# A change to a kernel

A Trainium2 kernel in raw Bass. Each change is traced through the code before it is run; then its result is given, and at the end why.

## The inputs

From the reference program:

~~~python
kernel_name = 'mk_seq_postln_d1_jaxref_r8_5bcde5'
_drawn_inputs = setup_inputs
def setup_inputs(seed: int=0):
    np.random.seed(seed)
    _w = jnp.asarray
    def _L0_attn_setup():
        import jax, jax.numpy as jnp
        import numpy as np
        HEADS = 64
        DIM_HEAD = 64
        SCALE = DIM_HEAD ** (-0.5)
        EPS = 1e-06
        key = jax.random.key(seed)
        ks = jax.random.split(key, 6)
        b, s, dim = (2, 512, 128)
        inner = HEADS * DIM_HEAD
        std = 0.02
        return {'x': jax.random.normal(ks[0], (b, s, dim), dtype=jnp.float32), 'Wq': jax.random.normal(ks[1], (dim, inner), dtype=jnp.float32) * std, 'Wk': jax.random.normal(ks[2], (dim, inner), dtype=jnp.float32) * std, 'Wv': jax.random.normal(ks[3], (dim, inner), dtype=jnp.float32) * std, 'Wo': jax.random.normal(ks[4], (inner, dim), dtype=jnp.float32) * std, 'bo': jnp.zeros((dim,), dtype=jnp.float32)}
    _L0_attn_in = _L0_attn_setup()
    def _L0_ffn_setup():
        import jax, jax.numpy as jnp
        import numpy as np
        BLOCK = 16
        _GRID = jnp.array([0.0, 0.5, 1.0, 1.5, 2.0, 3.0, 4.0, 6.0], dtype=jnp.float32)
        _MID = jnp.array([0.25, 0.75, 1.25, 1.75, 2.5, 3.5, 5.0], dtype=jnp.float32)
        def fp4_quant_dequant(x):
            shape = x.shape
            xb = x.reshape(shape[:-1] + (shape[-1] // BLOCK, BLOCK))
            scale = jnp.max(jnp.abs(xb), axis=-1, keepdims=True) / 6.0
            scale = jnp.maximum(scale, jnp.float32(1e-12))
            xn = xb / scale
            idx = jnp.searchsorted(_MID, jnp.abs(xn))
            q = _GRID[idx] * jnp.sign(xn) * scale
            return q.reshape(shape)
        def fp4_linear(x, w):
            xq = fp4_quant_dequant(x)
            wq = fp4_quant_dequant(w)
            return jnp.einsum('bsk,nk->bsn', xq, wq)
        key = jax.random.key(seed)
        k1, k2, k3, k4 = jax.random.split(key, 4)
        H, I = (128, 352)
        x = jax.random.normal(k1, (4, 512, H), dtype=jnp.float32)
        w_gate = jax.random.normal(k2, (I, H), dtype=jnp.float32) * 0.02
        w_up = jax.random.normal(k3, (I, H), dtype=jnp.float32) * 0.02
        w_down = jax.random.normal(k4, (H, I), dtype=jnp.float32) * 0.02
        return {'x': x, 'w_gate': w_gate, 'w_up': w_up, 'w_down': w_down}
    _L0_ffn_in = _L0_ffn_setup()
    _d = {'L0_attn_x': _L0_attn_in['x'], 'L0_attn_Wq': _L0_attn_in['Wq'], 'L0_attn_Wk': _L0_attn_in['Wk'], 'L0_attn_Wv': _L0_attn_in['Wv'], 'L0_attn_Wo': _L0_attn_in['Wo'], 'L0_attn_bo': _L0_attn_in['bo'], 'L0_ffn_w_gate': _L0_ffn_in['w_gate'], 'L0_ffn_w_up': _L0_ffn_in['w_up'], 'L0_ffn_w_down': _L0_ffn_in['w_down']}
    _x0 = _d['L0_attn_x']
    _d['L0_attn_x'] = jax.random.normal(jax.random.fold_in(jax.random.key(seed), 1), (32, 256, 128), dtype=_x0.dtype)
    del _x0
    return _d
def setup_inputs(seed=0):
    import zlib
    import numpy as np
    out = dict(_drawn_inputs(seed))
    spreads = {'L0_attn_bo': (0.0, 0.1)}
    factors = {'L0_attn_Wk': 5.071, 'L0_ffn_w_gate': 5.777, 'L0_ffn_w_up': 5.683, 'L0_ffn_w_down': 5.703}
    for name, (base, spread) in spreads.items():
        noise = np.random.default_rng([zlib.crc32(name.encode()), seed]).standard_normal(out[name].shape)
        drawn = base * np.exp(spread * noise) if base else spread * noise
        out[name] = jnp.asarray(drawn.astype(out[name].dtype))
    for name, factor in factors.items():
        out[name] = (out[name] * factor).astype(out[name].dtype)
    return out
~~~

## The kernel

This version passes the check below. Parts that the changes do not touch are left out, as marked.

~~~python
from contextlib import ExitStack
from dataclasses import dataclass
import concourse.bass as bass
from concourse import mybir
F32 = mybir.dt.float32
BF16 = mybir.dt.bfloat16
I32 = mybir.dt.int32
ALU = mybir.AluOpType
ACT = mybir.ActivationFunctionType
AX = mybir.AxisListType
P = 128
DIM = 128
HEADS = 64
DH = 64
HALF = DH // 2
T = 128
S = T // 2
VW = HALF + 1
PW = 2 * VW
VS = 36
FFN = 352
BLK = 16
EPS_NORM = 1e-6
EPS_LN = 1e-5
SCALE = DH ** -0.5
EC = 8
NC = HALF // EC
G = 8
NG = S // G
SLOTS = 3
QR = 2
SB = 4
NK = S // SB
OR = 2
EB = 4
NE = HALF // EB
NR = 4
GU_BANK = 2 * (SLOTS - 1)
WP = 88
DOWN = [(0, 128), (128, 128), (256, 96)]
USES = ([("v", c) for c in range(NC)] + [("k", c) for c in range(NC)]
        + [u for c in range(NC) for u in (("q", c), ("out", 2 * c), ("out", 2 * c + 1))])
SLOT = {u: i % SLOTS for i, u in enumerate(USES)}
WO_PARTS = [(0, 7), (7, 14), (14, 20), (20, 26), (26, 32)]
MAGIC = 1.5 * 2.0 ** 22
MAGIC_STEP = 0.75 * 2.0 ** 22
BELOW_ONE = 1.0 - 2.0 ** -23
@dataclass
class Turn:
# ... lines 50 to 52 left out
    def live(self, back):
        return 0 <= self.n - back < self.tiles
    def is_(self, n):
        return self.n == n
    @property
    def o(self): return self.n - 1
    @property
    def m(self): return self.n - 2
    @property
    def b(self): return self.n - 3
    @property
    def e(self): return self.n - 4
    @property
    def more(self): return self.live(-1)
    @property
    def front(self): return self.live(0)
    @property
    def attend(self): return self.live(1)
    @property
    def mid(self): return self.live(2)
    @property
    def back(self): return self.live(3)
    @property
    def end(self): return self.live(4)
def attention_ffn(nc, x, wq, wk, wv, wo, bo, w_gate, w_up, w_down, out):
    NT = x.shape[0] * x.shape[1] // T
# ... lines 79 to 81 left out
    with ctx:
        def sb(name, shape, dt=F32):
            return ctx.enter_context(nc.sbuf_tensor(name, shape, dt))
        def sem(name):
            return ctx.enter_context(nc.semaphore(name))
# ... lines 87 to 102 left out
        x_in = sb("x_in", [T, DIM])
        x_res = sb("x_res", [T, DIM])
        bo_b = sb("bo_b", [P, DIM])
        ident = sb("ident", [P, P])
        both = sb("both", [P, P])
        warm = sb("warm", [P, 1])
        consts = sb("consts", [P, 5])
        r1, x1, xm, xq = (sb(v, [T, DIM]) for v in ("r1", "x1", "xm", "xq"))
        xqT = sb("xqT", [P, T])
        xsc = sb("xsc", [T, 2, DIM // BLK])
        sig, h = (sb(v, [T, FFN]) for v in ("sig", "h"))
        hsc = sb("hsc", [T, 2, FFN // BLK])
        hqT = sb("hqT", [P, 3, T])
        x1b = [sb(f"x1b{i}", [T, DIM]) for i in range(2)]
        r2, y_out = (sb(v, [T, DIM]) for v in ("r2", "y_out"))
        st1, st2 = sb("st1", [T, 6]), sb("st2", [T, 6])
        mv1, mv2 = sb("mv1", [T, 2]), sb("mv2", [T, 2])
        ve1, rs1, ve2, rs2 = (sb(v, [T, 1]) for v in ("ve1", "rs1", "ve2", "rs2"))
        ps = ctx.enter_context(nc.psum_tensor("ps", [P, 8, 512], F32))
        TB0, TB1 = ps[:, 2 * SLOTS, :], ps[:, 2 * SLOTS + 1, :]
        DN = TB1[:, 3 * T:3 * T + DIM]
        H = TB1[:, 0:FFN]
        Y = TB0[:, 0:DIM]
        def slot_cols(u):
            k = 2 * SLOT[u]
            return ps[:, k:k + 2, :].rearrange("p b (e t) -> p (b e) t", t=P)
# ... lines 129 to 153 left out
        s_tree = sem("s_tree")
        s_ksps, s_ks = sem("s_ksps"), sem("s_ks")
        s_vhi, s_qhi, s_qlo = sem("s_vhi"), sem("s_qhi"), sem("s_qlo")
        s_vswap, s_qbd = sem("s_vswap"), sem("s_qbd")
        s_qstay, s_qstay_p = sem("s_qstay_act"), sem("s_qstay_pool")
        s_nrm, s_rec = sem("s_nrm"), sem("s_rec")
        s_ohi, s_olo, s_oswap = sem("s_ohi"), sem("s_olo"), sem("s_oswap")
        (s_xres, s_xb, s_y, s_r1, s_st1, s_agg1, s_ve1, s_rs1, s_x1, s_xmax, s_xsc, s_xrs, s_xn, s_xm, s_xk, s_xt, s_xs,
         s_xq, s_xqps, s_xqT, s_gate, s_up, s_sig, s_gs, s_h) = (sem(f"s_{v}") for v in (
             "xres xb y r1 st1 agg1 ve1 rs1 x1 xmax xsc xrs xn xm xk xt xs xq xqps xqT gate up sig gs h").split())
        (s_hmax, s_hsc, s_hrs, s_hn, s_hm, s_hk, s_ht, s_hs, s_hq, s_hps, s_hqT, s_dn, s_x1b, s_r2, s_st2, s_agg2,
         s_ve2, s_rs2, s_yo, s_store) = (sem(f"s_{v}") for v in (
             "hmax hsc hrs hn hm hk ht hs hq hps hqT dn x1b r2 st2 agg2 ve2 rs2 yo store").split())
        PER = {"k": NC - 1, "v": NC, "q": NC, "out": NG}
        def slot_read(it, u):
            kind, c = u
            if u == ("k", 0):
                return s_kfirst, it + 1
            return s_read[kind], (it - 1 if kind == "out" else it) * PER[kind] + (c if kind == "k" else c + 1)
# ... lines 173 to 186 left out
        def run_tiles(iteration):
            for n in range(NT + 4):
                iteration(Turn(n, n % 2, NT))
        block = ctx.enter_context(nc.Block())
        @block.sync
        def _(sp):
            gu = gu_raw.rearrange("p (g q k) -> p g q k", g=2, k=DIM)
            sp.dma_start(x_in[:, :], x_t[0:T, :]).then_inc(s_x, 16)
            for g, w in enumerate((w_gate, w_up)):
                sp.dma_start(gu[0:WP, g], w.rearrange("(q p) k -> p q k", p=WP)).then_inc(s_fload, 16)
            for k, w in (("v", wv), ("k", wk), ("q", wq)):
                sp.dma_start(stage[k], w).then_inc(s_wload[k], 16)
            for j in range(2):
                sp.dma_start(stage["o"][j * HEADS:(j + 1) * HEADS, :],
                             wo.rearrange("(i j e) n -> j i (e n)", j=2, e=HALF)[j]).then_inc(s_wload["o"], 16)
            sp.dma_start(dn_raw, w_down).then_inc(s_dload, 16)
            sp.dma_start(bo_b[:, :], bo.partition_broadcast(P)).then_inc(s_store, 16)
            sp.wait_ge(s_xps, 1)
            sp.dma_start(x_in[:, :], x_t[T:2 * T, :]).then_inc(s_x, 16)
            osw = swap[0:64, 0:2 * S * HALF].rearrange("p (l f r) -> p l f r", l=2, f=NE)
            vsw = swap[64:128, :].rearrange("p (l e) -> p l e", l=2)
            o4 = [o[:, :].rearrange("p (l f b r) -> p l b f r", l=2, f=NE, b=2) for o in o_st]
            v4 = [v[:, :].rearrange("p (l b e) -> p l b e", l=2, b=2) for v in v_st]
            def move(blocks4, stage_, done, count, step):
                dst, src = ((stage_, blocks4[64:128, :, 0]), (blocks4[64:128, :, 0], blocks4[0:64, :, 1]),
                            (blocks4[0:64, :, 1], stage_))[step]
                if count:
                    sp.wait_ge(done, count)
                sp.dma_start(dst, src).then_inc(done, 16)
            def q_move(l, par):
                e = (1 - par) * HALF
                sp.dma_start(qbd[par * 64:par * 64 + 64, l, :, par, e:e + HALF, :].rearrange("p k e s -> p k (e s)"),
                             qnat[e * 2:e * 2 + 64, l, par].rearrange("p k e s -> p k (e s)")).then_inc(s_qbd, 16)
            def iteration(t):
                if t.mid:
                    groups, om = ((t.m + 1) * NG), [(t.m * 48 + 16 * i) for i in range(3)]
                    sp.wait_ge(s_ohi, groups)
                    sp.wait_ge(s_olo, groups)
                    move(o4[t.par], osw, s_oswap, om[0], 0)
                if t.attend:
                    sp.wait_ge(s_qlo, (t.n * NC))
                    q_move(1, 0)
                    q_move(1, 1)
                if t.front:
                    vm, chunks = [(t.n * 48 + 16 * i) for i in range(3)], ((t.n + 1) * NC)
                    sp.wait_ge(s_vhi, chunks)
                    sp.wait_ge(s_read["v"], chunks)
                    move(v4[t.par], vsw, s_vswap, vm[0], 0)
                if t.mid:
                    move(o4[t.par], osw, s_oswap, om[1], 1)
                if t.front:
                    move(v4[t.par], vsw, s_vswap, vm[1], 1)
                if t.mid:
                    move(o4[t.par], osw, s_oswap, om[2], 2)
                if t.live(-2):
                    sp.wait_ge(s_xps, t.n + 2)
                    sp.dma_start(x_in[:, :], x_t[bass.ts(t.n + 2, T), :]).then_inc(s_x, 16)
                if t.mid:
                    if t.back:
                        sp.wait_ge(s_r1, t.b + 1)
                    sp.dma_start(x_res[:, :], x_t[bass.ts(t.m, T), :]).then_inc(s_xres, 16)
                if t.front:
                    move(v4[t.par], vsw, s_vswap, vm[2], 2)
                if t.end:
                    sp.wait_ge(s_yo, t.e + 1)
                    sp.dma_start(out_t[bass.ts(t.e, T), :], y_out[:, :]).then_inc(s_store, 16)
                if t.front:
                    if t.attend:
                        sp.wait_ge(s_done["out"], ((t.o + 1) * NG))
                    else:
                        sp.wait_ge(s_clear, 2)
                    sp.wait_ge(s_qhi, ((t.n + 1) * NC))
                    q_move(0, 0)
                    q_move(0, 1)
            run_tiles(iteration)
            sp.wait_ge(s_store, 16 * (NT + 1))
        @block.tensor
        def _(pe):
# ... lines 265 to 273 left out
            def transpose_down_weights():
                pe.wait_ge(s_wquant, 2)
                for c, (k0, kn) in enumerate(DOWN):
                    last = nc.tensor.transpose(TB1[0:kn, c * DIM:(c + 1) * DIM], dn_q[:, k0:k0 + kn], ident[:, :])
                last.then_inc(s_wT, 1)
            def three(dst, lhs, rhs):
                nc.tensor.matmul(dst, lhs(0), rhs(0), start=True, stop=False)
                nc.tensor.matmul(dst, lhs(0), rhs(1), start=False, stop=False)
                return nc.tensor.matmul(dst, lhs(1), rhs(0), start=False, stop=True)
# ... lines 283 to 371 left out
            def iteration(t):
                project(t, "v", 0)
                project(t, "v", 1)
                if t.is_(0):
                    pe.wait_ge(s_ffnw, 1)
                project(t, "v", 2)
                project(t, "v", 3)
                x_transpose(t)
                project(t, "k", 0)
                project(t, "k", 1)
                project(t, "k", 2)
                h_transpose(t)
                project(t, "k", 3)
                if t.is_(1):
                    transpose_down_weights()
                down(t)
                project(t, "q", 0)
                out_group(t, 0)
                k_sum(t)
                out_group(t, 1)
                xq_transpose(t)
                gate_up(t)
                project(t, "q", 1)
                out_group(t, 2)
                out_group(t, 3)
                project(t, "q", 2)
                out_group(t, 4)
                out_group(t, 5)
                wo_part(t, 0)
                wo_part(t, 1)
                project(t, "q", 3)
                out_group(t, 6)
                wo_part(t, 2)
                out_group(t, 7)
                wo_part(t, 3)
                wo_part(t, 4)
            run_tiles(iteration)
        @block.scalar
        def _(act):
            act.wait_ge(s_consts, 1)
            nc.scalar.activation(warm[:, :], consts[:, 1:2], ACT.Sigmoid)
            act.wait_ge(s_xps, 1)
            nc.scalar.copy(xT[0][:, 0, :], TB1[:, 0:T]).then_inc(s_xhi, 1)
            def weight_hi(k):
                act.wait_ge(s_wload[k], 16)
                nc.scalar.activation(wmat[k][:, 0].rearrange("p e (h m) -> p e h m", h=2), split_src[k], ACT.Copy,
                                     scale=SCALE if k == "q" else 1.0).then_inc(s_whi[k], 1)
            weight_hi("v")
            weight_hi("k")
            act.wait_ge(s_wT, 1)
            nc.scalar.copy(w_gu[:, :].rearrange("p (g n) -> p g n", g=2),
                           ps[:, GU_BANK:GU_BANK + 2, 0:FFN]).then_inc(s_ffnw, 1)
            weight_hi("q")
            def weight_o_hi():
                act.wait_ge(s_wload["o"], 32)
                nc.scalar.copy(w_o[:, 0, :], stage["o"]).then_inc(s_whi["o"], 1)
            def down_weights():
                act.wait_ge(s_wT, 2)
                for c, (k0, kn) in enumerate(DOWN):
                    last = nc.scalar.copy(w_dn[0:kn, c, :], TB1[0:kn, c * DIM:(c + 1) * DIM])
                last.then_inc(s_ffnw, 1)
            def v_hi(t, c):
                if not t.front:
                    return
                if c == 0 and t.is_(0):
                    act.wait_ge(s_clear, 1)
                if c == 0 and t.is_(1):
                    act.wait_ge(s_clear, 3)
                act.wait_ge(s_done["v"], t.n * NC + c + 1)
                dst = vst[t.par][:, 0].rearrange("p b s e -> p (b s) e")[:, :, c * EC:(c + 1) * EC]
                nc.scalar.copy(dst, slot_cols(("v", c)).rearrange("p e t -> p t e")).then_inc(s_vhi, 1)
            def x_hi(t):
                if t.more:
                    act.wait_ge(s_xps, t.n + 2)
                    nc.scalar.copy(xT[1 - t.par][:, 0, :], TB0[:, 0:T]).then_inc(s_xhi, 1)
            def k_first(t):
                if t.front:
                    act.wait_ge(s_done["k"], t.n * NC + 1)
                    if t.attend:
                        act.wait_ge(s_ksps, t.n)
                    nc.scalar.activation(k_acc[:, :].rearrange("p (e t) -> p e t", t=T), slot_cols(("k", 0)),
                                         ACT.Relu).then_inc(s_kfirst, 1)
            def q_stay(t, l, a):
                if not t.attend:
                    return
                if t.is_(1):
                    act.wait_ge(s_clear, 2)
                else:
                    act.wait_ge(s_done["out"], t.o * NG)
                act.wait_ge(s_qlo if l else s_qhi, t.n * NC)
                rows, e = slice(a * 64, a * 64 + 64), a * HALF
                nc.scalar.copy(qbd[rows, l, :, a, e:e + HALF, :].rearrange("p k e s -> p k (e s)"),
                               qnat[rows, l, a].rearrange("p k e s -> p k (e s)")).then_inc(s_qstay, 1)
            def hq_copy(t):
                if t.end:
                    act.wait_ge(s_hps, t.e + 1)
                    for i, (k0, kn) in enumerate(DOWN):
                        last = nc.scalar.copy(hqT[0:kn, i, :], TB1[0:kn, i * T:(i + 1) * T])
                    last.then_inc(s_hqT, 1)
            def k_sums(t):
                if t.front:
                    act.wait_ge(s_ksps, t.n + 1)
                    nc.scalar.copy(ks[:, :], TB0[:, 0:T]).then_inc(s_ks, 1)
            def x1_keep(t):
                if t.back:
                    act.wait_ge(s_x1, t.b + 1)
                    nc.scalar.copy(x1b[1 - t.par][:, :], x1[:, :]).then_inc(s_x1b, 1)
            def xq_copy(t):
                if t.back:
                    act.wait_ge(s_xqps, t.b + 1)
                    nc.scalar.copy(xqT[:, :], TB1[:, 0:T]).then_inc(s_xqT, 1)
            def q_hi(t, c):
                if not t.front:
                    return
                if c == 0 and t.attend:
                    act.wait_ge(s_qbd, t.n * 64)
                act.wait_ge(s_read["q"], t.n * NC + c + 1)
                src = q32[:, c % QR, :].rearrange("p (e a k s) -> p a k e s", a=2, k=NK, s=SB)
                for a in range(2):
                    last = nc.scalar.copy(qnat[:, 0, a, :, c * EC:(c + 1) * EC, :], src[:, a])
                last.then_inc(s_qhi, 1)
            def sigmoid(t):
                if t.back:
                    if t.end:
                        act.wait_ge(s_hs, t.e + 1)
                    act.wait_ge(s_gate, t.b + 1)
                    nc.scalar.activation(sig[:, :], TB0[:, 0:FFN], ACT.Sigmoid).then_inc(s_sig, 1)
            def h_step(t):
                if t.back:
                    act.wait_ge(s_hm, t.b + 1)
                    nc.scalar.activation(sig[:, :], sig[:, :], ACT.Identity, bias=consts[:, 3:4],
                                         scale=MAGIC_STEP).then_inc(s_hk, 1)
            def o_hi(t, g):
                if not t.attend:
                    return
                if g == 0 and t.is_(2):
                    act.wait_ge(s_wlo["o"], 1)
                if g == 0 and t.back:
                    act.wait_ge(s_y, t.b + 1)
                act.wait_ge(s_read["out"], t.o * NG + g + 1)
                src = o32[:, g % OR, :].rearrange("p (s b f e) -> p b f s e", b=2, f=NE, e=EB)
                for a in range(2):
                    last = nc.scalar.copy(ost[1 - t.par][:, 0, :, a, g * G:(g + 1) * G, :], src[:, a])
                last.then_inc(s_ohi, 1)
            def iteration(t):
                v_hi(t, 0)
                v_hi(t, 1)
                v_hi(t, 2)
                v_hi(t, 3)
                x_hi(t)
                k_first(t)
                if t.is_(0):
                    weight_o_hi()
                q_stay(t, 1, 0)
                hq_copy(t)
                q_stay(t, 0, 1)
                q_stay(t, 0, 0)
                k_sums(t)
                if t.is_(1):
                    down_weights()
                x1_keep(t)
                xq_copy(t)
                q_hi(t, 0)
                sigmoid(t)
                o_hi(t, 0)
                o_hi(t, 1)
                q_hi(t, 1)
                o_hi(t, 2)
                o_hi(t, 3)
                q_hi(t, 2)
                o_hi(t, 4)
                o_hi(t, 5)
                q_hi(t, 3)
                o_hi(t, 6)
                h_step(t)
                o_hi(t, 7)
            run_tiles(iteration)
        def blocks(a):
            return a.rearrange("p (b k) -> p b k", k=BLK)
        def per_block(a, like):
            return a.unsqueeze(2).to_broadcast([like.shape[0], like.shape[1] // BLK, BLK])
        @block.vector
        def _(dve):
            nc.vector.memset(consts[:, 0:1], -0.5)
            nc.vector.memset(consts[:, 2:3], 4.0)
            nc.vector.memset(consts[:, 3:4], MAGIC)
            nc.vector.memset(consts[:, 4:5], 1.0)
            nc.vector.memset(consts[:, 1:2], EPS_LN).then_inc(s_consts, 1)
            steps = [0]
            def link(ins):
                steps[0] += 1
                ins.then_inc(s_wstep, 1)
                dve.wait_ge(s_wstep, steps[0])
            dve.wait_ge(s_consts, 1)
            def quantise(raw, q, np_):
                nb, w = raw.shape[1] // BLK, raw.shape[1]
                raw, q, sc, rs = raw[0:np_], q[0:np_], w_sc[0:np_, 0:nb], w_sc[0:np_, 64:64 + nb]
                link(nc.vector.tensor_reduce(sc, blocks(raw), AX.X, ALU.max, apply_absolute_value=True))
                link(nc.vector.tensor_scalar(sc, sc, 1.0 / 6.0, 1e-12, ALU.mult, ALU.max))
                link(nc.vector.reciprocal(rs, sc))
                link(nc.vector.scalar_tensor_tensor(out=blocks(raw), in0=blocks(raw), scalar=BELOW_ONE,
                                                    in1=per_block(rs, raw), op0=ALU.mult, op1=ALU.mult))
                link(nc.vector.tensor_tensor(q.bitcast(I32), raw.bitcast(I32),
                                             consts[0:np_, 2:3].bitcast(I32).to_broadcast([np_, w]), ALU.bitwise_and))
                link(nc.vector.scalar_tensor_tensor(out=q, in0=q, scalar=MAGIC_STEP,
                                                    in1=consts[0:np_, 3:4].to_broadcast([np_, w]), op0=ALU.mult, op1=ALU.add))
                link(nc.vector.tensor_tensor(raw, q, raw, ALU.add))
                link(nc.vector.tensor_tensor(q, raw, q, ALU.subtract))
                nc.vector.tensor_tensor(blocks(q), blocks(q), per_block(sc, raw), ALU.mult).then_inc(s_wquant, 1)
            dve.wait_ge(s_fload, 32)
            quantise(gu_raw, gu_q, WP)
            dve.wait_ge(s_xhi, 1)
            nc.vector.tensor_tensor(xT[0][:, 1, :], TB1[:, 0:T], xT[0][:, 0, :], ALU.subtract).then_inc(s_xlo, 1)
            for k in "vkq":
                dve.wait_ge(s_whi[k], 1)
                for hh in range(2):
                    hi, lo = (wmat[k][:, l].rearrange("p e (h m) -> p e h m", h=2)[:, :, hh] for l in range(2))
                    if k == "q":
                        last = nc.vector.scalar_tensor_tensor(out=lo, in0=split_src["q"][:, :, hh], scalar=SCALE, in1=hi,
                                                              op0=ALU.mult, op1=ALU.subtract)
                    else:
                        last = nc.vector.tensor_tensor(lo, split_src[k][:, :, hh], hi, ALU.subtract)
                last.then_inc(s_wlo[k], 1)
            def down_quantise():
                dve.wait_ge(s_dload, 16)
                dve.wait_ge(s_wquant, 1)
                quantise(dn_raw, dn_q, P)
            def k_add(t, c):
                if not t.front:
                    return
                dve.wait_ge(s_done["k"], t.n * NC + c + 1)
                if c == 1:
                    dve.wait_ge(s_kfirst, t.n + 1)
                else:
                    dve.wait_ge(s_read["k"], t.n * PER["k"] + c - 1)
                acc = k_acc[:, :]
                nc.vector.scalar_tensor_tensor(out=acc, in0=slot_cols(("k", c)).rearrange("p e t -> p (e t)"), scalar=0.0,
                                               in1=acc, op0=ALU.max, op1=ALU.add).then_inc(s_read["k"], 1)
            def k_fold(t, i):
                if not t.front:
                    return
                if i:
                    dve.wait_ge(s_tree, t.n * 3 + i)
                else:
                    dve.wait_ge(s_read["k"], (t.n + 1) * PER["k"])
                w = EC * T >> (i + 1)
                nc.vector.tensor_tensor(k_acc[:, 0:w], k_acc[:, 0:w], k_acc[:, w:2 * w], ALU.add).then_inc(s_tree, 1)
            def v_lo(t, c):
                if not t.front:
                    return
                dve.wait_ge(s_vhi, t.n * NC + c + 1)
                hi, lo = (vst[t.par][:, l].rearrange("p b s e -> p (b s) e")[:, :, c * EC:(c + 1) * EC] for l in range(2))
                nc.vector.tensor_tensor(lo, slot_cols(("v", c)).rearrange("p e t -> p t e"), hi,
                                        ALU.subtract).then_inc(s_read["v"], 1)
            def x_lo(t):
                if t.more:
                    dve.wait_ge(s_xhi, t.n + 2)
                    nc.vector.tensor_tensor(xT[1 - t.par][:, 1, :], TB0[:, 0:T], xT[1 - t.par][:, 0, :],
                                            ALU.subtract).then_inc(s_xlo, 1)
            def q_scale(t, c):
                if not t.front:
                    return
                if c == 0:
                    dve.wait_ge(s_ks, t.n + 1)
                dve.wait_ge(s_done["q"], t.n * NC + c + 1)
                if not (t.is_(0) and c < QR):
                    dve.wait_ge(s_qlo, t.n * NC + c + 1 - QR)
                nc.vector.scalar_tensor_tensor(
                    out=q32[:, c % QR, :].rearrange("p (e t) -> p e t", t=T), in0=slot_cols(("q", c)), scalar=0.0,
                    in1=ks[:, :].unsqueeze(1).to_broadcast([P, EC, T]), op0=ALU.max, op1=ALU.mult
                ).then_inc(s_read["q"], 1)
            def norm_o(t, g):
                if t.attend:
                    dve.wait_ge(s_done["out"], t.o * NG + g + 1)
                    nc.vector.tensor_scalar(nrm[:, g % NR, :], slot_cols(("out", g))[:, :, HALF], EPS_NORM, None,
                                            ALU.add).then_inc(s_nrm, 1)
            def recip(t, g, count):
                if t.attend:
                    dve.wait_ge(s_nrm, t.o * NG + g + count)
                    r = slice(g % NR, g % NR + count)
                    nc.vector.reciprocal(rec[:, r, :], nrm[:, r, :]).then_inc(s_rec, count)
            def scale_o(t, g):
                if not t.attend:
                    return
                i = t.o * NG + g + 1
                dve.wait_ge(s_rec, i)
                if not (t.is_(1) and g < OR):
                    dve.wait_ge(s_olo, i - OR)
                nc.vector.tensor_tensor(
                    o32[:, g % OR, :].rearrange("p (s b e) -> p s b e", b=2, e=HALF),
                    slot_cols(("out", g))[:, :, 0:PW].rearrange("p s (b e) -> p s b e", b=2)[:, :, :, 0:HALF],
                    rec[:, g % NR, :].unsqueeze(2).unsqueeze(3).to_broadcast([P, G, 2, HALF]),
                    ALU.mult).then_inc(s_read["out"], 1)
            def top_bits(dst, src, out_sem):
                nc.vector.tensor_tensor(dst.bitcast(I32), src.bitcast(I32),
                                        consts[:, 2:3].bitcast(I32).to_broadcast([P, src.shape[1]]),
                                        ALU.bitwise_and).then_inc(out_sem, 1)
            def normalise(dst, src, sc, out_sem):
                nc.vector.scalar_tensor_tensor(out=blocks(dst), in0=blocks(src), scalar=BELOW_ONE,
                                               in1=per_block(sc, src), op0=ALU.mult, op1=ALU.mult).then_inc(out_sem, 1)
            def residual_1(t):
                if t.back:
                    dve.wait_ge(s_xb, t.b + 1)
                    dve.wait_ge(s_y, t.b + 1)
                    nc.vector.tensor_tensor(r1[:, :], Y, x_res[:, :], ALU.add).then_inc(s_r1, 1)
            def stats_1(t):
                if t.back:
                    dve.wait_ge(s_r1, t.b + 1)
                    nc.vector.bn_stats(st1[:, :], r1[:, :]).then_inc(s_st1, 1)
            def before_mean_1(t):
                if t.back:
                    dve.wait_ge(s_st1, t.b + 1)
            def mean_1(t):
                if t.back:
                    nc.vector.bn_aggr(mv1[:, :], st1[:, :]).then_inc(s_agg1, 1)
            def x_one(t):
                if t.back:
                    dve.wait_ge(s_rs1, t.b + 1)
                    nc.vector.scalar_tensor_tensor(out=x1[:, :], in0=r1[:, :], scalar=mv1[:, 0:1],
                                                   in1=rs1[:, 0:1].to_broadcast([T, DIM]), op0=ALU.subtract,
                                                   op1=ALU.mult).then_inc(s_x1, 1)
# ... lines 693 to 702 left out
            def x_recip(t):
                if t.back:
                    dve.wait_ge(s_xsc, t.b + 1)
                    nc.vector.reciprocal(xsc[:, 1, :], xsc[:, 0, :]).then_inc(s_xrs, 1)
            def x_norm(t):
                if t.back:
                    dve.wait_ge(s_xrs, t.b + 1)
                    normalise(xq[:, :], x1[:, :], xsc[:, 1, :], s_xn)
            def x_top(t):
                if t.back:
                    dve.wait_ge(s_xn, t.b + 1)
                    top_bits(xm[:, :], xq[:, :], s_xm)
            def x_step(t):
                if t.back:
                    dve.wait_ge(s_xm, t.b + 1)
                    nc.vector.scalar_tensor_tensor(out=xm[:, :], in0=xm[:, :], scalar=MAGIC_STEP,
                                                   in1=consts[:, 3:4].to_broadcast([T, DIM]), op0=ALU.mult,
                                                   op1=ALU.add).then_inc(s_xk, 1)
            def x_round(t):
                if t.back:
                    dve.wait_ge(s_xk, t.b + 1)
                    nc.vector.tensor_tensor(xq[:, :], xm[:, :], xq[:, :], ALU.add).then_inc(s_xt, 1)
            def x_grid(t):
                if t.back:
                    dve.wait_ge(s_xt, t.b + 1)
                    nc.vector.tensor_tensor(xq[:, :], xq[:, :], xm[:, :], ALU.subtract).then_inc(s_xs, 1)
            def residual_2(t):
                if t.end:
                    dve.wait_ge(s_dn, t.e + 1)
                    nc.vector.tensor_tensor(r2[:, :], DN, x1b[t.par][:, :], ALU.add).then_inc(s_r2, 1)
            def stats_2(t):
                if t.end:
                    dve.wait_ge(s_r2, t.e + 1)
                    nc.vector.bn_stats(st2[:, :], r2[:, :]).then_inc(s_st2, 1)
            def before_mean_2(t):
                if t.end:
                    dve.wait_ge(s_st2, t.e + 1)
            def mean_2(t):
                if t.end:
                    nc.vector.bn_aggr(mv2[:, :], st2[:, :]).then_inc(s_agg2, 1)
            def y(t):
                if t.end:
                    dve.wait_ge(s_rs2, t.e + 1)
                    dve.wait_ge(s_store, 16 * (t.e + 1))
                    nc.vector.scalar_tensor_tensor(out=y_out[:, :], in0=r2[:, :], scalar=mv2[:, 0:1],
                                                   in1=rs2[:, 0:1].to_broadcast([T, DIM]), op0=ALU.subtract,
                                                   op1=ALU.mult).then_inc(s_yo, 1)
            def gate_sig(t):
                if t.back:
                    dve.wait_ge(s_sig, t.b + 1)
                    nc.vector.tensor_tensor(sig[:, :], TB0[:, 0:FFN], sig[:, :], ALU.mult).then_inc(s_gs, 1)
            def h_up(t):
                if t.back:
                    dve.wait_ge(s_gs, t.b + 1)
                    dve.wait_ge(s_up, t.b + 1)
                    nc.vector.tensor_tensor(H, H, sig[:, :], ALU.mult).then_inc(s_h, 1)
            def h_max(t):
                if t.back:
# ... lines 761 to 768 left out
            def h_recip(t):
                if t.back:
                    dve.wait_ge(s_hsc, t.b + 1)
                    nc.vector.reciprocal(hsc[:, 1, :], hsc[:, 0, :]).then_inc(s_hrs, 1)
            def h_norm(t):
                if t.back:
                    dve.wait_ge(s_hrs, t.b + 1)
                    normalise(H, H, hsc[:, 1, :], s_hn)
            def h_top(t):
                if t.back:
                    dve.wait_ge(s_hn, t.b + 1)
                    top_bits(sig[:, :], H, s_hm)
            def h_round(t):
                if t.back:
                    dve.wait_ge(s_hk, t.b + 1)
                    nc.vector.tensor_tensor(H, H, sig[:, :], ALU.add).then_inc(s_ht, 1)
            def h_grid(t):
                if t.back:
                    dve.wait_ge(s_ht, t.b + 1)
                    nc.vector.tensor_tensor(h[:, :], H, sig[:, :], ALU.subtract).then_inc(s_hs, 1)
            def iteration(t):
                residual_1(t)
                stats_1(t)
                before_mean_1(t)
                v_lo(t, 0)
                mean_1(t)
                v_lo(t, 1)
                v_lo(t, 2)
                x_one(t)
                v_lo(t, 3)
                k_add(t, 1)
                x_max(t)
                k_add(t, 2)
                x_lo(t)
                x_scale(t)
                k_add(t, 3)
                x_recip(t)
                x_norm(t)
                residual_2(t)
                x_top(t)
                k_fold(t, 0)
                x_step(t)
                k_fold(t, 1)
                norm_o(t, 0)
                k_fold(t, 2)
                x_round(t)
                recip(t, 0, 1)
                x_grid(t)
                stats_2(t)
                q_scale(t, 0)
                before_mean_2(t)
                norm_o(t, 1)
                mean_2(t)
                recip(t, 1, 1)
# ... lines 823 to 836 left out
                h_norm(t)
                norm_o(t, 4)
                norm_o(t, 5)
                recip(t, 4, 2)
                h_top(t)
                scale_o(t, 4)
                y(t)
                norm_o(t, 6)
                scale_o(t, 5)
                q_scale(t, 3)
                norm_o(t, 7)
                recip(t, 6, 2)
                scale_o(t, 6)
                scale_o(t, 7)
                h_round(t)
                h_grid(t)
                if t.is_(0):
                    down_quantise()
            run_tiles(iteration)
        @block.gpsimd
        def _(pool):
            nc.gpsimd.memset(ident[:, :], 0.0)
            nc.gpsimd.memset(both[:, :], 0.0).then_inc(s_iota, 1)
            pool.wait_ge(s_iota, 1)
            pool.wait_ge(s_consts, 1)
            nc.gpsimd.affine_select(out=ident[:, :], in_=ident[:, :], compare_op=ALU.not_equal, fill=1.0, base=0,
                                    pattern=[[-1, P]], channel_multiplier=1)
            for i, base in enumerate((0, -DH, DH)):
                ins = nc.gpsimd.affine_select(out=both[:, :], in_=both[:, :], compare_op=ALU.not_equal, fill=1.0,
                                              base=base, pattern=[[-1, P]], channel_multiplier=1)
                if i < 2:
                    ins.then_inc(s_iota, 1)
                    pool.wait_ge(s_iota, 2 + i)
            ins.then_inc(s_const, 1)
            pool.wait_ge(s_wT, 1)
            nc.gpsimd.memset(vst[0][:, 0, :, :, HALF:VS], 1.0)
            nc.gpsimd.memset(vst[0][:, 1, :, :, HALF:VS], 0.0).then_inc(s_clear, 1)
            pool.wait_ge(s_wlo["k"], 1)
            nc.gpsimd.memset(q_bd[:, :].bitcast(F32), 0.0).then_inc(s_clear, 1)
            pool.wait_ge(s_wlo["q"], 1)
            nc.gpsimd.memset(vst[1][:, 0, :, :, HALF:VS], 1.0)
            nc.gpsimd.memset(vst[1][:, 1, :, :, HALF:VS], 0.0).then_inc(s_clear, 1)
            pool.wait_ge(s_whi["o"], 1)
            nc.gpsimd.tensor_tensor(w_o[:, 1, :], stage["o"], w_o[:, 0, :], ALU.subtract).then_inc(s_wlo["o"], 1)
            pool.wait_ge(s_store, 16)
            def q_lo(t, c):
                if not t.front:
                    return
                pool.wait_ge(s_qhi, t.n * NC + c + 1)
                e = slice(c * EC, (c + 1) * EC)
                src = q32[:, c % QR, :].rearrange("p (e a k s) -> p a k e s", a=2, k=NK, s=SB)
                for a in range(2):
                    last = nc.gpsimd.tensor_tensor(qnat[:, 1, a, :, e, :], src[:, a], qnat[:, 0, a, :, e, :], ALU.subtract)
                last.then_inc(s_qlo, 1)
            def o_lo(t, g):
                if not t.attend:
                    return
                pool.wait_ge(s_ohi, t.o * NG + g + 1)
                src = o32[:, g % OR, :].rearrange("p (s b f e) -> p b f s e", b=2, f=NE, e=EB)
                hi, lo = (ost[1 - t.par][:, l, :, :, g * G:(g + 1) * G, :] for l in range(2))
                for a in range(2):
                    last = nc.gpsimd.tensor_tensor(lo[:, :, a], src[:, a], hi[:, :, a], ALU.subtract)
                last.then_inc(s_olo, 1)
            def rstd(tile, agg, mv, ve, rs, s_ve, s_rs):
                pool.wait_ge(agg, tile + 1)
                nc.gpsimd.tensor_tensor(ve[:, :], mv[:, 1:2], consts[:, 1:2], ALU.add).then_inc(s_ve, 1)
                pool.wait_ge(s_ve, tile + 1)
                nc.gpsimd.tensor_tensor(rs[:, :], ve[:, :], consts[:, 0:1], ALU.pow).then_inc(s_rs, 1)
            def rstd_1(t):
                if t.back:
                    rstd(t.b, s_agg1, mv1, ve1, rs1, s_ve1, s_rs1)
            def rstd_2(t):
                if t.end:
                    rstd(t.e, s_agg2, mv2, ve2, rs2, s_ve2, s_rs2)
            def q_stay(t):
                if not t.attend:
                    return
                if t.is_(1):
                    pool.wait_ge(s_clear, 3)
                else:
                    pool.wait_ge(s_done["out"], t.o * NG)
                pool.wait_ge(s_qlo, t.n * NC)
                if t.back:
                    pool.wait_ge(s_rs1, t.b + 1)
                    pool.wait_ge(s_x1, t.b + 1)
                held = qnat[64:128, 1, 1].rearrange("p k e s -> p k (e s)")
                nc.gpsimd.tensor_tensor(qbd[64:128, 1, :, 1, HALF:DH, :].rearrange("p k e s -> p k (e s)"),
                                        held, consts[64:128, 4:5].unsqueeze(2).to_broadcast([64, NK, HALF * SB]),
                                        ALU.mult).then_inc(s_qstay_p, 1)
                pool.wait_ge(s_qstay_p, t.n)
            def x_bias(t):
                if t.mid:
                    pool.wait_ge(s_xres, (t.m + 1) * 16)
                    nc.gpsimd.tensor_tensor(x_res[:, :], x_res[:, :], bo_b[:, :], ALU.add).then_inc(s_xb, 1)
            def x_back(t):
                if t.back:
                    pool.wait_ge(s_xs, t.b + 1)
                    nc.gpsimd.tensor_tensor(blocks(xq[:, :]), blocks(xq[:, :]), per_block(xsc[:, 0, :], xq[:, :]),
                                            ALU.mult).then_inc(s_xq, 1)
            def h_back(t):
                if t.back:
                    pool.wait_ge(s_hs, t.b + 1)
                    nc.gpsimd.tensor_tensor(blocks(h[:, :]), blocks(h[:, :]), per_block(hsc[:, 0, :], h[:, :]),
                                            ALU.mult).then_inc(s_hq, 1)
            def iteration(t):
                rstd_1(t)
                q_stay(t)
                x_back(t)
                rstd_2(t)
                q_lo(t, 0)
                o_lo(t, 0)
                o_lo(t, 1)
                q_lo(t, 1)
                o_lo(t, 2)
                o_lo(t, 3)
                q_lo(t, 2)
                o_lo(t, 4)
                o_lo(t, 5)
                x_bias(t)
                o_lo(t, 6)
                h_back(t)
                o_lo(t, 7)
                q_lo(t, 3)
            run_tiles(iteration)
_INS = ['L0_attn_x', 'L0_attn_Wq', 'L0_attn_Wk', 'L0_attn_Wv', 'L0_attn_Wo', 'L0_attn_bo', 'L0_ffn_w_gate',
        'L0_ffn_w_up', 'L0_ffn_w_down']
def kernel(**inputs):
    import numpy as _np
    import concourse.bacc as _bacc
# ... lines 966 to 970 left out
    for name in _INS:
        a = _np.ascontiguousarray(inputs[name])
        arrays[f"in_{name}"] = a
        args.append(nc.dram_tensor(f"in_{name}", a.shape, _mybir.dt.from_np(a.dtype), kind="ExternalInput").ap())
    shape = inputs['L0_attn_x'].shape
    args.append(nc.dram_tensor("out_0", tuple(shape), _mybir.dt.float32, kind="ExternalOutput").ap())
# ... lines 977 to 980 left out
~~~

## The check

Each version is built for the chip and then run in the instruction-level simulator with its race detector on. The run must end, and the outputs must be finite and agree with the reference within bounds. A version can fail by a data race, a semaphore race, a deadlock, NaN or inf, wrong values, a read of memory that it has not written, or a refusal by the build. The simulator fills memory that was never written with NaN and refuses most reads of bytes that still belong to an earlier tile. The race detector takes semaphore waits and drains, with what follows from them, as order. Queue order serves between TensorE's matmuls and transposes, except in the row-tile case below; on another engine it does not order a compute instruction's write after an earlier compute instruction's read, whatever the distance. It also counts as data races, when nothing orders them, two engines on one PSUM bank and 32-partition quadrant, reads included; two matmuls from different row tiles of one tiling mode into one bank and quadrant; and two Pool instructions in which different Q7 cores both read or both write the same 16 partitions, the cores being counted from each operand's start partition. A wait on an engine's compute instruction covers its earlier compute instructions. Most reads of SBUF or PSUM bytes last written under another tensor's name are refused, padding included.

## Change 1, to the kernel above

~~~diff
--- before.py
+++ after.py
@@ -106,7 +106,7 @@
         ident = sb("ident", [P, P])
         both = sb("both", [P, P])
         warm = sb("warm", [P, 1])
-        consts = sb("consts", [P, 5])
+        consts = sb("consts", [P, 6])
         r1, x1, xm, xq = (sb(v, [T, DIM]) for v in ("r1", "x1", "xm", "xq"))
         xqT = sb("xqT", [P, T])
         xsc = sb("xsc", [T, 2, DIM // BLK])
@@ -117,7 +117,8 @@
         r2, y_out = (sb(v, [T, DIM]) for v in ("r2", "y_out"))
         st1, st2 = sb("st1", [T, 6]), sb("st2", [T, 6])
         mv1, mv2 = sb("mv1", [T, 2]), sb("mv2", [T, 2])
-        ve1, rs1, ve2, rs2 = (sb(v, [T, 1]) for v in ("ve1", "rs1", "ve2", "rs2"))
+        small = sb("small", [T, 6])
+        ve1, rs1, ve2, rs2, nm, nb = (small[:, i:i + 1] for i in range(6))
         ps = ctx.enter_context(nc.psum_tensor("ps", [P, 8, 512], F32))
         TB0, TB1 = ps[:, 2 * SLOTS, :], ps[:, 2 * SLOTS + 1, :]
         DN = TB1[:, 3 * T:3 * T + DIM]
@@ -162,8 +163,8 @@
          s_xq, s_xqps, s_xqT, s_gate, s_up, s_sig, s_gs, s_h) = (sem(f"s_{v}") for v in (
              "xres xb y r1 st1 agg1 ve1 rs1 x1 xmax xsc xrs xn xm xk xt xs xq xqps xqT gate up sig gs h").split())
         (s_hmax, s_hsc, s_hrs, s_hn, s_hm, s_hk, s_ht, s_hs, s_hq, s_hps, s_hqT, s_dn, s_x1b, s_r2, s_st2, s_agg2,
-         s_ve2, s_rs2, s_yo, s_store) = (sem(f"s_{v}") for v in (
-             "hmax hsc hrs hn hm hk ht hs hq hps hqT dn x1b r2 st2 agg2 ve2 rs2 yo store").split())
+         s_ve2, s_rs2, s_nm, s_nb, s_yo, s_store) = (sem(f"s_{v}") for v in (
+             "hmax hsc hrs hn hm hk ht hs hq hps hqT dn x1b r2 st2 agg2 ve2 rs2 nm nb yo store").split())
         PER = {"k": NC - 1, "v": NC, "q": NC, "out": NG}
         def slot_read(it, u):
             kind, c = u
@@ -218,15 +219,15 @@
                 sp.dma_start(qbd[par * 64:par * 64 + 64, l, :, par, e:e + HALF, :].rearrange("p k e s -> p k (e s)"),
                              qnat[e * 2:e * 2 + 64, l, par].rearrange("p k e s -> p k (e s)")).then_inc(s_qbd, 16)
             def iteration(t):
+                if t.attend:
+                    sp.wait_ge(s_qlo, (t.n * NC))
+                    q_move(1, 0)
+                    q_move(1, 1)
                 if t.mid:
                     groups, om = ((t.m + 1) * NG), [(t.m * 48 + 16 * i) for i in range(3)]
                     sp.wait_ge(s_ohi, groups)
                     sp.wait_ge(s_olo, groups)
                     move(o4[t.par], osw, s_oswap, om[0], 0)
-                if t.attend:
-                    sp.wait_ge(s_qlo, (t.n * NC))
-                    q_move(1, 0)
-                    q_move(1, 1)
                 if t.front:
                     vm, chunks = [(t.n * 48 + 16 * i) for i in range(3)], ((t.n + 1) * NC)
                     sp.wait_ge(s_vhi, chunks)
@@ -421,7 +422,6 @@
             act.wait_ge(s_wT, 1)
             nc.scalar.copy(w_gu[:, :].rearrange("p (g n) -> p g n", g=2),
                            ps[:, GU_BANK:GU_BANK + 2, 0:FFN]).then_inc(s_ffnw, 1)
-            weight_hi("q")
             def weight_o_hi():
                 act.wait_ge(s_wload["o"], 32)
                 nc.scalar.copy(w_o[:, 0, :], stage["o"]).then_inc(s_whi["o"], 1)
@@ -501,6 +501,12 @@
                     act.wait_ge(s_hm, t.b + 1)
                     nc.scalar.activation(sig[:, :], sig[:, :], ACT.Identity, bias=consts[:, 3:4],
                                          scale=MAGIC_STEP).then_inc(s_hk, 1)
+            def y(t):
+                if t.end:
+                    act.wait_ge(s_store, 16 * (t.e + 1))
+                    act.wait_ge(s_nb, t.e + 1)
+                    nc.scalar.activation(y_out[:, :], r2[:, :], ACT.Identity, bias=nb[:, 0:1],
+                                         scale=rs2[:, 0:1]).then_inc(s_yo, 1)
             def o_hi(t, g):
                 if not t.attend:
                     return
@@ -517,14 +523,16 @@
                 v_hi(t, 0)
                 v_hi(t, 1)
                 v_hi(t, 2)
+                if t.is_(0):
+                    weight_hi("q")
                 v_hi(t, 3)
                 x_hi(t)
                 k_first(t)
                 if t.is_(0):
                     weight_o_hi()
                 q_stay(t, 1, 0)
+                q_stay(t, 0, 1)
                 hq_copy(t)
-                q_stay(t, 0, 1)
                 q_stay(t, 0, 0)
                 k_sums(t)
                 if t.is_(1):
@@ -535,15 +543,16 @@
                 sigmoid(t)
                 o_hi(t, 0)
                 o_hi(t, 1)
+                y(t)
                 q_hi(t, 1)
                 o_hi(t, 2)
                 o_hi(t, 3)
                 q_hi(t, 2)
                 o_hi(t, 4)
+                h_step(t)
                 o_hi(t, 5)
                 q_hi(t, 3)
                 o_hi(t, 6)
-                h_step(t)
                 o_hi(t, 7)
             run_tiles(iteration)
         def blocks(a):
@@ -556,6 +565,7 @@
             nc.vector.memset(consts[:, 2:3], 4.0)
             nc.vector.memset(consts[:, 3:4], MAGIC)
             nc.vector.memset(consts[:, 4:5], 1.0)
+            nc.vector.memset(consts[:, 5:6], -1.0)
             nc.vector.memset(consts[:, 1:2], EPS_LN).then_inc(s_consts, 1)
             steps = [0]
             def link(ins):
@@ -582,7 +592,7 @@
             quantise(gu_raw, gu_q, WP)
             dve.wait_ge(s_xhi, 1)
             nc.vector.tensor_tensor(xT[0][:, 1, :], TB1[:, 0:T], xT[0][:, 0, :], ALU.subtract).then_inc(s_xlo, 1)
-            for k in "vkq":
+            def weight_lo(k):
                 dve.wait_ge(s_whi[k], 1)
                 for hh in range(2):
                     hi, lo = (wmat[k][:, l].rearrange("p e (h m) -> p e h m", h=2)[:, :, hh] for l in range(2))
@@ -592,6 +602,8 @@
                     else:
                         last = nc.vector.tensor_tensor(lo, split_src[k][:, :, hh], hi, ALU.subtract)
                 last.then_inc(s_wlo[k], 1)
+            weight_lo("v")
+            weight_lo("k")
             def down_quantise():
                 dve.wait_ge(s_dload, 16)
                 dve.wait_ge(s_wquant, 1)
@@ -740,13 +752,6 @@
             def mean_2(t):
                 if t.end:
                     nc.vector.bn_aggr(mv2[:, :], st2[:, :]).then_inc(s_agg2, 1)
-            def y(t):
-                if t.end:
-                    dve.wait_ge(s_rs2, t.e + 1)
-                    dve.wait_ge(s_store, 16 * (t.e + 1))
-                    nc.vector.scalar_tensor_tensor(out=y_out[:, :], in0=r2[:, :], scalar=mv2[:, 0:1],
-                                                   in1=rs2[:, 0:1].to_broadcast([T, DIM]), op0=ALU.subtract,
-                                                   op1=ALU.mult).then_inc(s_yo, 1)
             def gate_sig(t):
                 if t.back:
                     dve.wait_ge(s_sig, t.b + 1)
@@ -790,10 +795,12 @@
                 residual_1(t)
                 stats_1(t)
                 before_mean_1(t)
+                mean_1(t)
                 v_lo(t, 0)
-                mean_1(t)
                 v_lo(t, 1)
                 v_lo(t, 2)
+                if t.is_(0):
+                    weight_lo("q")
                 x_one(t)
                 v_lo(t, 3)
                 k_add(t, 1)
@@ -809,11 +816,11 @@
                 k_fold(t, 0)
                 x_step(t)
                 k_fold(t, 1)
+                x_round(t)
+                k_fold(t, 2)
                 norm_o(t, 0)
-                k_fold(t, 2)
-                x_round(t)
+                x_grid(t)
                 recip(t, 0, 1)
-                x_grid(t)
                 stats_2(t)
                 q_scale(t, 0)
                 before_mean_2(t)
@@ -840,16 +847,15 @@
                 recip(t, 4, 2)
                 h_top(t)
                 scale_o(t, 4)
-                y(t)
-                norm_o(t, 6)
                 scale_o(t, 5)
                 q_scale(t, 3)
+                h_round(t)
+                norm_o(t, 6)
                 norm_o(t, 7)
                 recip(t, 6, 2)
                 scale_o(t, 6)
+                h_grid(t)
                 scale_o(t, 7)
-                h_round(t)
-                h_grid(t)
                 if t.is_(0):
                     down_quantise()
             run_tiles(iteration)
@@ -876,6 +882,7 @@
             pool.wait_ge(s_wlo["q"], 1)
             nc.gpsimd.memset(vst[1][:, 0, :, :, HALF:VS], 1.0)
             nc.gpsimd.memset(vst[1][:, 1, :, :, HALF:VS], 0.0).then_inc(s_clear, 1)
+            pool.wait_ge(s_tree, 3)
             pool.wait_ge(s_whi["o"], 1)
             nc.gpsimd.tensor_tensor(w_o[:, 1, :], stage["o"], w_o[:, 0, :], ALU.subtract).then_inc(s_wlo["o"], 1)
             pool.wait_ge(s_store, 16)
@@ -908,6 +915,10 @@
             def rstd_2(t):
                 if t.end:
                     rstd(t.e, s_agg2, mv2, ve2, rs2, s_ve2, s_rs2)
+                    nc.gpsimd.tensor_tensor(nm[:, :], mv2[:, 0:1], consts[:, 5:6], ALU.mult).then_inc(s_nm, 1)
+                    pool.wait_ge(s_rs2, t.e + 1)
+                    pool.wait_ge(s_nm, t.e + 1)
+                    nc.gpsimd.tensor_tensor(nb[:, :], nm[:, :], rs2[:, :], ALU.mult).then_inc(s_nb, 1)
             def q_stay(t):
                 if not t.attend:
                     return
@@ -916,9 +927,12 @@
                 else:
                     pool.wait_ge(s_done["out"], t.o * NG)
                 pool.wait_ge(s_qlo, t.n * NC)
-                if t.back:
-                    pool.wait_ge(s_rs1, t.b + 1)
+                if t.mid:
+                    pool.wait_ge(s_olo, t.o * NG)
+                if t.back:
                     pool.wait_ge(s_x1, t.b + 1)
+                if t.end:
+                    pool.wait_ge(s_hq, t.e + 1)
                 held = qnat[64:128, 1, 1].rearrange("p k e s -> p k (e s)")
                 nc.gpsimd.tensor_tensor(qbd[64:128, 1, :, 1, HALF:DH, :].rearrange("p k e s -> p k (e s)"),
                                         held, consts[64:128, 4:5].unsqueeze(2).to_broadcast([64, NK, HALF * SB]),
@@ -934,12 +948,13 @@
                     nc.gpsimd.tensor_tensor(blocks(xq[:, :]), blocks(xq[:, :]), per_block(xsc[:, 0, :], xq[:, :]),
                                             ALU.mult).then_inc(s_xq, 1)
             def h_back(t):
-                if t.back:
-                    pool.wait_ge(s_hs, t.b + 1)
+                if t.end:
+                    pool.wait_ge(s_hs, t.e + 1)
                     nc.gpsimd.tensor_tensor(blocks(h[:, :]), blocks(h[:, :]), per_block(hsc[:, 0, :], h[:, :]),
                                             ALU.mult).then_inc(s_hq, 1)
             def iteration(t):
                 rstd_1(t)
+                h_back(t)
                 q_stay(t)
                 x_back(t)
                 rstd_2(t)
@@ -949,14 +964,13 @@
                 q_lo(t, 1)
                 o_lo(t, 2)
                 o_lo(t, 3)
+                x_bias(t)
                 q_lo(t, 2)
                 o_lo(t, 4)
                 o_lo(t, 5)
-                x_bias(t)
+                q_lo(t, 3)
                 o_lo(t, 6)
-                h_back(t)
                 o_lo(t, 7)
-                q_lo(t, 3)
             run_tiles(iteration)
 _INS = ['L0_attn_x', 'L0_attn_Wq', 'L0_attn_Wk', 'L0_attn_Wv', 'L0_attn_Wo', 'L0_attn_bo', 'L0_ffn_w_gate',
         'L0_ffn_w_up', 'L0_ffn_w_down']
~~~

### Trace

1. The hunks in the diff's order:
- `consts` grows to six columns.
- `ve1, rs1, ve2, rs2` become columns 0 to 3 of one tensor `small`; `nm` and `nb` are columns 4 and 5.
- `s_nm`, `s_nb` are new semaphores.
- SP: the two `q_move(1, …)` go ahead of the first `o4` move.
- ACT: `weight_hi("q")` moves into trip 0 after `v_hi(t, 2)`; a new `y` follows `o_hi(t, 1)`; `q_stay(t, 0, 1)` and `hq_copy` swap; `h_step` precedes `o_hi(t, 5)`.
- DVE: memset of `consts[:, 5:6]`; the weight loop becomes `weight_lo`, with "q" after `v_lo(t, 2)` of trip 0; `y` is removed; `mean_1`, `x_round`, `x_grid`, `norm_o(0)`, `norm_o(6)`, `h_round` and `h_grid` move.
- Pool: a wait on `s_tree` 3; `nm` and `nb` products; new `q_stay` waits; `h_back` runs one trip later; `x_bias` and `q_lo(t, 3)` run earlier.

2. Names and operands. `small[:, i:i + 1]` is [128, 1], so `ve[:, :]` and `rs1[:, 0:1].to_broadcast` still apply. `quantise` assigns its own local `nb`, leaving the outer one alone. ACT's new instruction has bias `nb[:, 0:1]` and scale `rs2[:, 0:1]`; the Trainium skill's ScalarE page allows per-partition pointer operands for both, and `h_step` already uses Identity with a bias pointer. The Pool products touch only SBUF. Column 5 is written before the memset that carries `.then_inc(s_consts, 1)`, and Pool executes `pool.wait_ge(s_consts, 1)`, which covers it.

3. Value of `y`. `nm` = mean × −1.0, `nb` = nm × rs2, and the output is rs2·r2 + nb = (r2 − mean)·rs2. This matches the removed subtract-then-multiply apart from rounding.

4. Does ACT read `r2`, `rs2` and `nb` after they are written? It waits `s_nb` at t.e + 1. Pool increments that after waiting `s_rs2` and `s_nm`, and after `pool.wait_ge(agg, tile + 1)`. `s_agg2` comes from `mean_2`, behind `s_st2` and `s_r2`. All three are covered.

5. The removed DVE `y` carried waits on `s_rs2` and `s_store`. Can `residual_2` of trip n+1 overwrite `r2` while ACT `y` of trip n reads it? In trip n, `h_round` waits `s_hk` at t.b + 1, and `h_step` follows `y` on ACT, so that wait covers `y`. Trips n = 4 through NT+2 have `t.back`; trip NT+3 has `y` but no successor. `residual_2` is later on DVE, so the write is ordered.
The same fact covers the Pool side: `rstd_2` of n+1 waits `s_agg2`, which DVE reaches after that `s_hk` wait, so `rs2`, `nm` and `nb` are rewritten after both readers. `mv2` is rewritten by `mean_2` after `s_nb`, hence after the `nm` read.

6. `y_out` and the store. At e=0 the wait is `s_store` 16, the bias load. At e=1 it is 32, the store of tile 0. At the last, e=NT−1, it is 16·NT. SP issues each store after `s_yo`, so one is in flight. The final SP wait, 16·(NT+1), matches.

7. `q_stay` on Pool starts at partition 64, so its cores differ from those of 128-row instructions. Is every earlier Pool instruction finished? Trip n−1 now ends `q_lo(3)`, `o_lo(6)`, `o_lo(7)`; trip n adds `rstd_1` and `h_back` in front.
- n=1: `s_qlo` 4 is on the last instruction of trip 0, and no `o_lo` ran.
- n=2: `s_olo` must reach t.o·NG = 8; trip 1 produced eight.
- n=3: `s_olo` 16, and `s_x1` 1. The removed `s_rs1` wait is implied, because `x_one` itself waits `s_rs1` at t.b + 1.
- n=4: `s_hq` 1 covers `h_back`, the instruction just in front.
- n=NT: `s_olo` 8(NT−1), produced by trip NT−1; later trips return at `if not t.attend`.
The trailing `pool.wait_ge(s_qstay_p, t.n)` still separates the followers.

8. `h_back` a trip later. Does `h` or `hsc` change beneath it? It runs in trip n+1 after waiting `s_hs` t.e + 1, the previous trip's `h_grid`. The next writers of `hsc` and `h` come on DVE after `h_up`, which waits `s_up`. PE's order puts `h_transpose(t)` ahead of `gate_up(t)`. The body of `h_transpose` is left out; as the reader of the product it is the consumer of `s_hq`, whose counts per tile are unchanged. For `h`, an independent printed path also exists where `q_stay` runs; for `hsc` the argument rests on that consumer. At n=NT+3, `s_hs` NT has been produced by trip NT+2.

9. Could the earlier `h_back` block form a cycle? It sits behind `rstd_1`, which needs `mean_1`, now ahead of all `v_lo`. `residual_1` needs `s_y` and `s_xb` from the previous trip. PE's `h_transpose` then gets its input, and project k3 follows. No return edge.

10. ACT `y` blocks the queue until `s_nb`. Pool reaches `rstd_2` after `q_stay` and `x_back`; `x_back` needs `x_grid`, and `mean_2` needs `norm_o(1)`, thus out group 1. With slots mod 3, out 1 is use 10 and reuses use 7 (k3), freed by `k_add(3)`. None of these waits for ACT work after `y`; `hq_copy`, `k_sums` and `xq_copy` precede it.

11. The late part of the trip. `h_step` needs `h_top`, which DVE runs ahead of `scale_o(4)`. `h_round` needs `h_step`, which needs `o_hi(4)`, which needs `scale_o(4)`: already issued. `q_scale(3)` needs `q_lo(1)`. `scale_o(6)` needs `o_lo(4)`, before Pool's `q_lo(3)`; `scale_o(7)` needs `o_lo(5)`, fed by `o_hi(5)` behind `h_step`. Out 6 and out 7 (uses 18, 19) reuse out 4 and out 5 (uses 15, 16), both scaled before `norm_o(6)` now. The queues drain.

12. Same-engine overwrites on DVE. `norm_o(6)` rewrites `nrm` slot 2; `recip(t, 6, 2)` waits `s_nrm` on group 7, covering earlier `rec` reads. The `nrm` write follows out 6, whose slot needed `scale_o(4)`, itself behind `s_rec`. `x_round` and `x_grid` keep `s_xk` and `s_xt`; `k_fold(2)` keeps `s_tree` 3n+2; `mean_1` stays after the `s_st1` wait.

13. Start-up. ACT `weight_hi("q")` needs the load and project v2; DVE `weight_lo("q")` needs `s_whi["q"]`. Pool's `vst[1]` memset waits `s_wlo["q"]`, and trip 1's `v_hi` waits `s_clear` 3. The placement of `stage["q"]` is left out. Still, SP's first writes into `swap` in trip 0 need `s_vhi` 4 and `s_read["v"]` 4, both behind the moved weight work. `s_tree` 3 needs only trip 0's K folds, which do not need `w_o`; `q_scale(2)` waits `s_qlo` 1, later on Pool. No cycle.

14. SP order. `q_move(1)` at n follows the previous trip's wait `s_done["out"]` (or `s_clear` 2 at n=0), so `qbd` is free. Counts to `s_qbd` remain 64n. The `o4` moves keep their own waits. ACT's `q_hi(0)` overwrites `qnat` after DVE saw `s_ks`, behind every `q_stay`. `x_bias` waits `s_xres`, whose DMA needs nothing later from Pool in that trip.

15. No fault was found. The riskiest new access is ACT's read of `r2` in `y` against the next `residual_2`; `dve.wait_ge(s_hk, t.b + 1)` in `h_round` closes it. Next come the Pool cores around `q_stay`, closed by the `s_olo`, `s_x1` and `s_hq` waits. The residue is the unprinted `h_transpose` and aliasing lines. The forecast is a pass.

Verdict before the run: it passes the check (chance of passing: 84 in 100).

### Result

The version passed the check. It also gave the right result on a Trainium2 chip.

## Why change 1 passed

A near version failed with a data race:

~~~text
RaceCondition: Serialization hazard (Pool instruction with Q7 core 4 reading SBUF partitions 64-79 then Pool instruction with Q7 core 0 reading SBUF partitions 64-79): the earlier instruction is Pool instruction #50 and engine Pool is only synchronized with Pool instructions through #46 when the current instruction issues; two Q7 cores both reading, or both writing, the same 16 SBUF partitions at the same time can corrupt data and hang the Pool engine (seen on trn2 hardware). Make the Pool engine wait for the earlier instruction's completion before it issues the current one.
Earlier instruction:
[cut]
~~~

From that version to this one:

~~~diff
--- before.py
+++ after.py
@@ -928,4 +928,6 @@
                     pool.wait_ge(s_done["out"], t.o * NG)
                 pool.wait_ge(s_qlo, t.n * NC)
+                if t.mid:
+                    pool.wait_ge(s_olo, t.o * NG)
                 if t.back:
                     pool.wait_ge(s_x1, t.b + 1)
~~~

The place most easily broken is Pool's `q_stay`. Its multiply has operands starting at partition 64, so core 0 reads partitions 64-79, which core 4 reads in the `o_lo` instructions starting at partition 0. The message states the deciding rule: Pool must wait for the earlier instruction to complete before it issues the second.

In the kernel before the change, `q_lo(t, 3)` ended Pool's trip, so `pool.wait_ge(s_qlo, t.n * NC)` covered every Pool instruction of the earlier trips; from n=3 the `s_rs1` and `s_x1` waits covered the `rstd_1` that follows them. Change 1 puts `q_lo(t, 3)` ahead of `o_lo(t, 6)` and `o_lo(t, 7)`. Each `o_lo` issues two instructions, so four now lie beyond that wait. The near version's message fits: synchronised through #46, conflicting with #50, four instructions later.

The near version lacked exactly `if t.mid:` / `pool.wait_ge(s_olo, t.o * NG)`. The trip is likely n=2: there the count is 8, the increment on trip 1's last `o_lo`. At n=1 no `o_lo` has run. From n=3, `pool.wait_ge(s_x1, t.b + 1)` reaches past them, since `x_one` waits `s_rs1`, set by that trip's `rstd_1` after them. From n=4, `s_hq` also covers the `h_back` placed in front.

The trace in hindsight. The forecast was right. Step 7 decided it: it set out the new order `q_lo(3)`, `o_lo(6)`, `o_lo(7)` and closed n=2 with `s_olo` at 8, the wait whose absence made the near version race. It also correctly closed n=3 through `s_x1` and n=4 through `s_hq`.



Step 8 rested partly on the left-out `h_transpose` and `h_max`, and step 13 on the unprinted placement of `stage["q"]`. The passing run leaves no reported race, deadlock or wrong value in those places under the check. The chip run shows a right result there, without proving the unprinted orderings.

To carry over. When Pool instructions are reordered around one whose operands start at another partition, check that the last instruction before it, and not merely the one formerly last, is covered by a completion wait on every trip, the early trips without the later stages' waits included.
